# A change to a kernel

A Trainium2 kernel in raw Bass. Each change is traced through the code before it is run; then its result is given, and at the end why.

## The inputs

From the reference program:

~~~python
kernel_name = 'mk_lm_tower_d1_tok_ids768_r4_c03f96'
~~~

The reference program's inputs, by name, type and shape:

~~~text
x: int32 [8, 256]
mask_BS_f1_0: float32 [8, 256]
L0_tok_W3: float32 [64, 5, 3]
L0_tok_W5: float32 [64, 5, 5]
L0_tok_W7: float32 [64, 5, 7]
L0_tok_ln_gamma: float32 [192]
L0_tok_ln_beta: float32 [192]
L0_attn_Wq: float32 [192, 256]
L0_attn_Wk: float32 [192, 256]
L0_attn_Wv: float32 [192, 256]
L0_attn_Wo: float32 [256, 192]
L0_attn_Wg: float32 [192, 192]
L0_ffn_router_w: float32 [192, 8]
L0_ffn_w_gate: float32 [8, 192, 192]
L0_ffn_w_up: float32 [8, 192, 192]
L0_ffn_w_down: float32 [8, 192, 192]
L0_ffn_ws_gate: float32 [192, 768]
L0_ffn_ws_up: float32 [192, 768]
L0_ffn_ws_down: float32 [768, 192]
L0_ffn_sg_w: float32 [192, 1]
L0_ffn_sg_b: float32 [1]
~~~

## The kernel

This version passes the check below. Parts that the changes do not touch are left out, as marked.

~~~python
from contextlib import ExitStack
import concourse.bass as bass
import numpy as np
from concourse import mybir
F32 = mybir.dt.float32
F32R = mybir.dt.float32r
I32 = mybir.dt.int32
U32 = mybir.dt.uint32
ALU = mybir.AluOpType
AX = mybir.AxisListType
ACT = mybir.ActivationFunctionType
AX = mybir.AxisListType
P = 128
B, S, D = 8, 256, 192
TILES = B * S // P
GROUPS = 4
GT = TILES // GROUPS
GN = GT * P
HALF = TILES // 2
# ... lines 20 to 23 left out
EXPERTS, HID = 8, 192
# ... lines 25 to 27 left out
SHARED = 768
WARM = 12
SECOND = (4, 5)
HTILES = SHARED // P
CHUNK = 2 * HID
CHUNKS = EXPERTS + 2 * SHARED // CHUNK
ROUTER = 32
WIN_LO = 64
UROWS = WIN_LO + WIN
def pieces(xt, blocks, cols, tok):
    for a, b in ((0, 0), (0, 1), (1, 0), (2, 2), (2, 3)):
        yield xt[:, a, tok], blocks[:, b, cols]
def tower(nc, windows, classes, conv_w, tok_mask, gamma, beta, w_qk, w_vg, w_o, ident_in, w_gu, w_dn, w_sdn,
          w_router, gate_bias, counting, out):
    ctx = ExitStack()
    with ctx:
# ... lines 44 to 49 left out
        bank = [ctx.enter_context(nc.psum_tensor(f"bank{i}", [P, 512], F32)) for i in range(8)]
        h = sb("h", [P, TILES, D])
        ident = sb("ident", [P, P])
# ... lines 53 to 64 left out
        below, steps = count[:, 0:P], count[:, P:P + TILES]
# ... lines 66 to 88 left out
        xn = sa("xn", [P, GT, D])
        xt = sa("xt", [P, 3, GN], F32R)
# ... lines 91 to 109 left out
        x3 = sb("x3", [P, TILES, D + 1])
        x3t = sb("x3t", [P, 3, B * S], F32R)
        hid = sb("hid", [P, HTILES, GN])
        sg = sb("sg", [P, 2, GN])
        wdn = sb("wdn", [P, EXPERTS, 2, D])
        wsdn = sb("wsdn", [P, HTILES, D])
# ... lines 116 to 166 left out
        s_T = sem("s_T")
        s_hi = sem("s_hi")
        s_lo = sem("s_lo")
# ... lines 170 to 196 left out
        s_T3 = sem("s_T3")
        s_hi3 = sem("s_hi3")
# ... lines 199 to 211 left out
        s_scat = [[sem(f"s_scat{k}{half}") for half in range(2)] for k in range(2)]
# ... lines 213 to 219 left out
        s_sdn = sem("s_sdn")
        s_shr = sem("s_shr")
# ... lines 222 to 233 left out
        s_back = [sem(f"s_back{g}") for g in range(GROUPS)]
# ... lines 235 to 250 left out
        def _(sp):
            sp.dma_start(cls[:, :], classes).then_inc(s_cls, 16)
            sp.dma_start(ids[:, 0, :], windows[:, 0:GN]).then_inc(s_win0, 16)
            sp.dma_start(msk[:, :], tok_mask).then_inc(s_msk, 16)
            sp.dma_start(gam[:, :], gamma).then_inc(s_gb, 16)
            sp.dma_start(bet[:, :], beta).then_inc(s_gb, 16)
            sp.dma_start(ident[:, :], ident_in).then_inc(s_idn, 16)
            sp.dma_start(raw_qk, w_qk).then_inc(s_aw, 16)
            sp.dma_start(raw_vg, w_vg).then_inc(s_aw, 16)
            sp.dma_start(wo[:, :, :], w_o).then_inc(s_idn, 16)
            sp.dma_start(ids[:, 1, :], windows[:, GN:2 * GN]).then_inc(s_win, 16)
            sp.dma_start(count[:, :], counting).then_inc(s_cst, 16)
            sp.dma_start(raw_r[:, :, :], w_router).then_inc(s_cst, 16)
            sp.dma_start(gb[:, :], gate_bias).then_inc(s_cst, 16)
            sp.wait_ge(s_const, 1)
            sp.dma_start(sorted_x.rearrange("(s p) d -> p s d", p=P),
                         zero[:, :].unsqueeze(1).to_broadcast([P, SLOTS, D + 1])).then_inc(s_zx, 16)
            sp.wait_ge(s_wlo, 2)
            for g in range(GROUPS):
                if g in (1, 2):
                    sp.wait_ge(s_oh, g)
                    sp.wait_ge(s_win, 16 * g)
                    sp.dma_start(ids[:, (g + 1) % 2, :], windows[:, (g + 1) * GN:(g + 2) * GN]).then_inc(s_win, 16)
                for j in range(LANES):
                    if g:
                        sp.wait_ge(s_glo, LANES * (g - 1) + j + 1)
                    sp.dma_start(stage[:, j, :, :], w_gu[:, LANES * g + j, :, :]).then_inc(s_wst[j], 16)
            sp.wait_ge(s_pv, 8 * GROUPS)
            sp.dma_start(wsdn[:, :, :], w_sdn).then_inc(s_wsdn, 16)
            sp.dma_start(wdn[:, :, :, :], w_dn).then_inc(s_wdn, 16)
            def load(i, odd):
                for j in range(LANES):
                    sp.dma_start(xs[:, odd, j, :], sorted_x[bass.ds((i * LANES + j) * P, P), :]
                                 ).then_inc(s_xl[odd * LANES + j], 16)
            for k in range(2):
                for half in range(2):
                    sp.wait_ge(s_scat[k][half], 16 * HALF)
            load(0, 0)
            load(1, 1)
            sp.wait_ge(s_kept, 1)
            load(2, 0)
            with sp.Fori(0, (ROUNDS - 3) // 2) as n:
                for k in range(2):
                    sp.wait_ge(s_kept, 2 * n + k + 2)
                    load(2 * n + k + 3, 1 - k)
            for odd in range(2):
                sp.wait_ge(s_st[odd], 16 * LANES * ((ROUNDS + 1 - odd) // 2))
            for g in range(GROUPS):
                for k in range(2):
                    row = 1 + (k * GROUPS + g) * GN
                    sp.dma_start(back[k][:, g * GT:(g + 1) * GT, :],
# ... lines 302 to 308 stand in the diff
        def _(pool):
            pool.memset(zero[:, :], 0.0).then_inc(s_const, 1)
            pool.memset(half_neg[:, :], -0.5).then_inc(s_const, 1)
            pool.memset(qz[:, :, :], 0.0).then_inc(s_const, 1)
            def rsqrt(k, g):
                pool.wait_ge(s_ve[k], g + 1)
                out = rstd[:, k, :] if k < 2 else rstd3[:, bass.ds(g * GT, GT)]
                var = var_eps[:, k, :] if k < 2 else var_eps3[:, bass.ds(g * GT, GT)]
                pool.tensor_tensor(out, var, half_neg[:, :], ALU.pow).then_inc(s_rs[k], 1)
            def affine(g, n):
                wait_apart(pool, s_ev, 8 * g + n + 1)
                diag = sT[:, n % 4, :].rearrange("p (b q) -> p b q", q=P)[:, 0::2, :]
                pool.affine_select(out=diag, in_=diag, compare_op=ALU.is_ge, fill=0.0, base=0,
                                   pattern=[[0, 2], [1, P]], channel_multiplier=-1).then_inc(s_mask, 1)
            def low_chunk(g, j):
                pool.wait_ge(s_ghi, LANES * g + j + 1)
                at = bass.ds((LANES * g + j) * CHUNK, CHUNK)
                pool.tensor_tensor(wgu[:, 1::2, at], stage[:, j, :, :], wgu[:, 0::2, at].bitcast(F32),
                                   ALU.subtract).then_inc(s_glo, 1)
            def attention(g, before, more):
                if before:
# ... lines 330 to 343 left out
                if before and more:
# ... lines 345 to 350 left out
            pool.tensor_tensor(wvg[:, 1::2, :], raw_vg, wvg[:, 0::2, :].bitcast(F32), ALU.subtract).then_inc(s_wlo, 1)
            rsqrt(1, 0)
            attention(0, False, True)
            with pool.Fori(1, GROUPS - 1) as g:
                attention(g, True, True)
            attention(GROUPS - 1, True, False)
            low_chunk(GROUPS - 1, 2)
            rsqrt(2, GROUPS - 1)
            pool.wait_ge(s_zx, 16)
            for k in range(2):
                pool.wait_ge(s_pos, k + 1)
                for t in range(TILES):
                    half = t // HALF
                    if k == 0:
                        pool.wait_ge(s_no, 1)
                    elif t % HALF == 0:
                        pool.wait_ge(s_no, 2 + half)
                    pool.indirect_dma_start(out=sorted_x, out_offset=bass.IndirectOffsetOnAxis(
                        ap=pos[:, k, t:t + 1].bitcast(U32), axis=0), in_=x3[:, t, :], in_offset=None,
                        bounds_check=SLOTS * P - 1, oob_is_err=True).then_inc(s_scat[k][half], 16)
            def store(i, odd):
                wait_apart(pool, s_dest, i + 1)
                for j in range(LANES):
                    wait_apart(pool, s_ys, LANES * i + j + 1)
                    pool.indirect_dma_start(out=routed, out_offset=bass.IndirectOffsetOnAxis(
                        ap=dest[:, odd, j:j + 1].bitcast(U32), axis=0), in_=ys[:, odd, j, :], in_offset=None,
                        bounds_check=2 * (TILES + LANES) * P, oob_is_err=True).then_inc(s_st[odd], 16)
            with pool.Fori(0, ROUNDS // 2) as n:
                for k in range(2):
                    store(2 * n + k, k)
            store(ROUNDS - 1, 0)
        @block.scalar
        def _(act):
            act.dma_start(cw[:, :], conv_w).then_inc(s_cw, 16)
            act.wait_ge(s_const, 1)
            act.activation(rstd3[:, 0:1], zero[:, 0:1], ACT.Exp)
            def embed(g):
                for t in range(GT):
                    if t % 2 == 0:
                        act.wait_ge(s_conv, 2 * g + t // 2 + 1)
# ... lines 391 to 398 stand in the diff
                    act.wait_ge(s_proj, 8 * g + m + 1)
                    wait(act, s_phi, 6 * g + (-2, 0, 1, 3)[m])
                    act.activation(xp1[:, m % 2, :], bank[2 + m % 2][:, :], ACT.Copy, bias=1.0).then_inc(s_act, 1)
                    act.activation(ex[:, m % 2, :], bank[2 + m % 2][:, :], ACT.Exp).then_inc(s_act, 1)
            def values_gates(g):
                for t in range(GT):
                    act.wait_ge(s_proj, 8 * g + 5 + t)
                    b = bank[2 + t % 2]
                    v = vp[:, t, :, :].rearrange("p (a b) c -> p a (b c)", b=2)
                    for odd in range(2):
                        act.activation(v[:, :, 3 * HD * odd:3 * HD * odd + HD],
                                       b[:, 0:256].rearrange("p (a b c) -> p a b c", a=2, b=2)[:, :, odd, :],
# ... lines 411 to 419 stand in the diff
                    act.wait_ge(s_sc, 8 * g + n + 1)
                    if n >= 4:
                        act.wait_ge(s_pv, 8 * g + n - 3)
                    act.activation(sT[:, n % 4, :], bank[4 + n % 2][:, 0:384], ACT.Copy).then_inc(s_ev, 1)
                    if n >= 3 and n % 2:
                        numerators(g, n // 2 - 1)
                    if n == 6 and more:
                        high(g + 1)
                    if n == 3 and not more:
                        high3(0)
                    if n in (1, 3, 5) and more or n == 1:
                        high_chunk(g, n // 2 if more else 2)
                    if n == 6 and not more:
                        high3(1)
                numerators(g, 3)
                if not more:
                    high3(2)
            def numerators(g, hd):
# ... lines 438 to 460 left out
            with act.Fori(1, GROUPS - 1) as g:
# ... lines 462 to 465 left out
            attention(GROUPS - 1, False)
# ... lines 467 to 471 left out
            def shared(g, first, behind):
                for m in range(first, behind):
                    act.wait_ge(s_sgu, HTILES * g + m + 1)
                    wait(act, s_hid, HTILES * g + m - 1)
# ... lines 476 to 481 left out
            high3(GROUPS - 1)
            shared(0, 4, 5)
            logits(GROUPS - 1)
# ... lines 485 to 487 left out
            shared(0, 5, HTILES)
            shared(1, 0, HTILES)
            shared(2, 0, HTILES)
# ... lines 491 to 502 left out
            def round_(i, odd, before, more):
# ... lines 504 to 508 left out
                if before:
# ... lines 510 to 521 left out
            shared(3, 0, HTILES)
        @block.vector
        def _(dve):
# ... lines 525 to 535 left out
                dve.wait_ge(s_mv[k], g * GT + GT)
                dve.tensor_scalar(var_eps[:, k, :] if k < 2 else var_eps3[:, bass.ds(g * GT, GT)], mv[:, k, :, 1], eps, None, ALU.add).then_inc(s_ve[k], 1)
                if k == 2:
                    dve.tensor_copy(mean3[:, bass.ds(g * GT, GT)], mv[:, k, :, 0]).then_inc(s_mean, 1)
            def embedding_norm(g, n):
                dve.wait_ge(s_rs[0], g + 1)
                for t in range(GT):
                    dve.scalar_tensor_tensor(out=emb[:, t, :], in0=emb[:, t, :], scalar=mv[:, 0, t, 0:1],
                                             in1=gam[:, :], op0=ALU.subtract, op1=ALU.mult).then_inc(s_gam, 1)
                for t in range(GT):
                    dve.wait_ge(s_gam, GT * g + t + 1)
                    dve.scalar_tensor_tensor(out=tile_of(h, g, t)[:, 0, :], in0=emb[:, t, :],
                                             scalar=rstd[:, 0, t:t + 1],
                                             in1=bet[:, :], op0=ALU.mult, op1=ALU.add).then_inc(s_h0, 1)
                wait_apart(dve, s_h0, GT * g + GT)
            def normed(g):
                dve.wait_ge(s_rs[1], g + 1)
                for t in range(GT):
# ... lines 554 to 561 stand in the diff
                for m in (2 * pair, 2 * pair + 1):
                    dve.wait_ge(s_act, 8 * g + 2 * m + 2)
                    parts = [(kphi[:, pair, :], slice(0, P))] if m % 2 == 0 else \
                        [(qz[0:HD, 2 * pair, :], slice(0, HD)), (qz[HD:P, 2 * pair + 1, :], slice(HD, P))]
                    for dst, r in parts:
                        dve.scalar_tensor_tensor(out=dst, in0=ex[r, m % 2, :], scalar=1.0, in1=xp1[r, m % 2, :],
                                                 op0=ALU.min, op1=ALU.max).then_inc(s_phi, 1)
            def reciprocals(g):
                dve.wait_ge(s_denT, g + 1)
                for odd in range(2):
                    dve.tensor_scalar(den[:, :, odd::2, 0],
                                      bank[4 + odd][:, 384:384 + 2 * GT].rearrange("p (t c) -> p t c", t=GT),
                                      1e-6, None, ALU.max).then_inc(s_den, 1)
                dve.wait_ge(s_den, 2 * g + 2)
                dve.reciprocal(rec[:, :, :, 0], den[:, :, :, 0]).then_inc(s_rec, 1)
                dve.wait_ge(s_rec, g + 1)
                dve.tensor_copy(recB[:, :, :, :], rec[:, :, :, :].to_broadcast([P, GT, HEADS, HD])).then_inc(s_recB, 1)
            def divide(g):
# ... lines 580 to 585 left out
            def gated(g):
                for t in range(GT):
                    dve.wait_ge(s_wo, 2 * g + t // 2 + 1)
                    b = bank[2 + t // 2]
                    gg = gate_of(g, t)[:, 0, :]
                    dve.scalar_tensor_tensor(out=gg, in0=gg, scalar=1.0,
                                             in1=b[:, (t % 2) * D:(t % 2 + 1) * D], op0=ALU.add,
                                             op1=ALU.mult).then_inc(s_wog, 1)
            def residual(g):
                for t in range(GT):
                    hh = tile_of(h, g, t)
                    dve.wait_ge(s_wog, 4 * g + t + 1)
                    dve.scalar_tensor_tensor(out=hh, in0=gate_of(g, t), scalar=0.5, in1=hh, op0=ALU.mult,
                                             op1=ALU.add).then_inc(s_res, 1)
            def normed3(g):
                dve.wait_ge(s_mean, g + 1)
                dve.wait_ge(s_rs[2], g + 1)
                for t in range(GT * g, GT * g + GT):
# ... lines 604 to 613 stand in the diff
                dve.wait_ge(s_lg, g + 1)
                dve.tensor_copy(lg[:, g * GT:(g + 1) * GT, :],
                                bank[7][:, 0:GT * ROUTER].rearrange("p (t c) -> p t c", t=GT)[:, :, 0:EXPERTS + 1]
                                ).then_inc(s_lgv, 1)
            def shared_hidden(g, m):
                dve.wait_ge(s_sg, HTILES * g + m + 1)
                dve.tensor_tensor(hid[:, m, :], bank[3 + 2 * (m % 2)][:, :], sg[:, m % 2, :],
                                  ALU.mult).then_inc(s_hid, 1)
            def attention(g, before, more):
                if more:
                    dve.wait_ge(s_win, 16 * g + 16)
                    make_onehot(g + 1)
                features(g, 0)
                if before:
                    reciprocals(g - 1)
                features(g, 1)
                if before:
                    divide(g - 1)
# ... lines 632 to 637 left out
                if before:
# ... lines 639 to 643 left out
                if before:
# ... lines 645 to 647 left out
                if before:
# ... lines 649 to 653 left out
            dve.tensor_tensor(cwr[WIN_LO:UROWS, :], cw[WIN_LO:UROWS, :], cwr[WIN_LO:UROWS, :].bitcast(F32),
                              ALU.subtract).then_inc(s_cwr, 1)
# ... lines 656 to 658 left out
            statistics(0, 0, lambda t: emb[:, t, :], 1e-12, s_emb)
            dve.wait_ge(s_gb, 32)
            embedding_norm(0, 0)
            statistics(1, 0, lambda t: tile_of(h, 0, t)[:, 0, :], 1e-5)
            dve.wait_ge(s_whi, 1)
            dve.tensor_tensor(wqk[:, 1::2, :], raw_qk[:, :, :], wqk[:, 0::2, :].bitcast(F32),
                              ALU.subtract).then_inc(s_wlo, 1)
            normed(0)
            low(0)
            dve.wait_ge(s_const, 5)
            attention(0, False, True)
            with dve.Fori(1, GROUPS - 1) as g:
                attention(g, True, True)
            dve.wait_ge(s_cst, 48)
            dve.tensor_copy(x3[:, :, D], token_no).then_inc(s_no, 1)
            dve.wait_ge(s_wr, 2)
            dve.tensor_tensor(wr[:, 1::2, :], raw_r[:, :, :], wr[:, 0::2, :].bitcast(F32), ALU.subtract).then_inc(s_wr, 1)
            attention(GROUPS - 1, True, False)
# ... lines 677 to 684 stand in the diff
            gated(GROUPS - 1)
            residual(GROUPS - 1)
            logits(1)
            dve.wait_ge(s_res, GT * GROUPS)
            statistics(2, GROUPS - 1, lambda t: tile_of(h, GROUPS - 1, t)[:, 0, :], 1e-5)
            shared_hidden(0, 1)
            dve.memset(run[:, :, :, :], 0.0).then_inc(s_clear, 1)
            dve.memset(ends[:, :, :], 0.0).then_inc(s_clear, 1)
            normed3(GROUPS - 1)
            shared_hidden(0, 2)
            logits(2)
            shared_hidden(0, 3)
            low3(GROUPS - 1)
            logits(GROUPS - 1)
            chain = [0]
            def step(ins):
                chain[0] += 1
                ins.then_inc(s_r, 1)
                dve.wait_ge(s_r, chain[0])
            all3 = [P, TILES, EXPERTS]
            def choose(k):
# ... lines 706 to 709 left out
                if k == 0:
                    shared_hidden(0, HTILES - 1)
                step(dve.tensor_tensor(pick[:, k, :, :], tmp[:, :, :], tmp2[:, :, 0:1].to_broadcast(all3), ALU.is_equal))
            dve.wait_ge(s_lgv, GROUPS)
            step(dve.tensor_reduce(best[:, 0, :, 0], lg[:, :, 0:EXPERTS], AX.X, ALU.max))
            dve.tensor_tensor(tmp[:, :, :], lg[:, :, 0:EXPERTS], best[:, 0, :, :].to_broadcast(all3),
                              ALU.subtract).then_inc(s_diff, 1)
# ... lines 717 to 735 left out
            step(dve.tensor_tensor(wide[:, :, :], total.unsqueeze(2).to_broadcast(wide3),
                                   steps.unsqueeze(1).to_broadcast(wide3), ALU.is_gt))
# ... lines 738 to 744 left out
            step(dve.tensor_tensor(tmp[:, :, :], bank[0][:, 0:P].rearrange("p (t e) -> p t e", t=TILES), tmp[:, :, :],
                                   ALU.add))
            for k in range(2):
                step(dve.tensor_tensor(tmp2[:, :, :], tmp[:, :, :], pick[:, k, :, :], ALU.mult))
                step(dve.tensor_reduce(pos_f[:, k, :], tmp2[:, :, :], AX.X, ALU.add))
                dve.tensor_copy(pos[:, k, :], pos_f[:, k, :]).then_inc(s_pos, 1)
            dve.wait_ge(s_sdn, 2)
            shared_hidden(1, 0)
            slot3 = [1, SLOTS, EXPERTS]
            step(dve.tensor_tensor(at_slot[:, :, :], slot_no[0:1, :].unsqueeze(2).to_broadcast(slot3),
                                   ends[0:1, 1, 4:].unsqueeze(1).to_broadcast(slot3), ALU.is_ge))
            step(dve.tensor_reduce(expert_f[:, :, 0], at_slot[:, :, :], AX.X, ALU.add))
            dve.tensor_scalar(expert[:, :], expert_f[:, :, 0], float(EXPERTS - 1), None, ALU.min).then_inc(s_eid, 1)
            shared_hidden(1, 1)
            step(dve.tensor_scalar(alpha[:, 0, :], one[:, :, 0], 0.5, 0.5, ALU.mult, ALU.add))
            step(dve.tensor_scalar(alpha[:, 1, :], alpha[:, 0, :], -1.0, 1.0, ALU.mult, ALU.add))
            step(dve.tensor_tensor(tmp2[:, :, 1], best[:, 0, :, 0], best[:, 1, :, 0], ALU.add))
            step(dve.reciprocal(tmp2[:, :, 2], tmp2[:, :, 1]))
# ... lines 763 to 772 stand in the diff
                                             op1=ALU.add).then_inc(s_shr, 1)
            def second_rows(half):
                dve.wait_ge(s_scat[0][half], 16 * HALF)
                no = x3[:, half * HALF:(half + 1) * HALF, D]
                dve.tensor_scalar(no, no, float(TILES * P), None, ALU.add).then_inc(s_no, 1)
# ... lines 778 to 787 stand in the diff
                dve.wait_ge(s_xhi, 2 * i + 2)
                dve.scalar_tensor_tensor(out=pad[:, :], in0=xs[:, odd, :, D], scalar=0.0,
                                         in1=spare[:, odd * LANES:(odd + 1) * LANES], op0=ALU.is_equal,
                                         op1=ALU.mult).then_inc(s_pad, 1)
                dve.tensor_tensor(xst[:, 1, :], bank[0][:, 0:LANES * P], xst[:, 0, :].bitcast(F32),
                                  ALU.subtract).then_inc(s_xlo, 1)
                dve.tensor_tensor(xst[D1:P, 2, :], bank[1][0:D1, 0:LANES * P], xst[0:D1, 2, :].bitcast(F32),
                                  ALU.subtract).then_inc(s_xlo, 1)
                dve.wait_ge(s_pad, i + 1)
                dve.tensor_tensor(dest_f[:, odd, :], pad[:, :], xs[:, odd, :, D], ALU.add).then_inc(s_kept, 1)
            def round_(i, more, odd, before):
                for j in range(LANES):
                    dve.wait_ge(s_si, LANES * i + j + 1)
                    dve.tensor_tensor(hs[:, j, :], bank[2 + j][:, HID:2 * HID], sgs[:, j, :],
                                      ALU.mult).then_inc(s_hs, 1)
                dve.wait_ge(s_kept, i + 1)
                if not isinstance(before, int) or before:
                    dve.wait_ge(s_st[odd], 16 * LANES * before)
                dve.tensor_copy(dest[:, odd, :], dest_f[:, odd, :]).then_inc(s_dest, 1)
# ... lines 807 to 814 stand in the diff
                    round_(2 * n + k, True, k, n)
            round_(ROUNDS - 1, False, 0, ROUNDS // 2)
            def add_routed(tiles):
                for k in range(2):
                    for t in tiles:
                        if k == 0:
                            dve.wait_ge(s_back[t // GT], 32)
                        else:
                            dve.wait_ge(s_sum[0], t + 1)
                        dve.scalar_tensor_tensor(out=h[:, t, :], in0=back[k][:, t, :], scalar=gates[:, k, t:t + 1],
                                                 in1=h[:, t, :], op0=ALU.mult, op1=ALU.add).then_inc(s_sum[k], 1)
            for m in range(HTILES):
                shared_hidden(3, m)
                if m in (3, 4):
                    add_routed(range(2 * m - 6, 2 * m - 4))
# ... lines 830 to 836 stand in the diff
                pe.wait_ge(s_oh, g + 1)
                wait(pe, s_lo, 2 * g)
                for t in range(GT):
                    mm = pe.matmul(bank[t // 2][:, (t % 2) * D:(t % 2 + 1) * D], onehot[:, t * P:(t + 1) * P],
                                   cwr[:, :], start=True, stop=True)
                    if t % 2:
                        mm.then_inc(s_conv, 1)
# ... lines 844 to 850 stand in the diff
            def scores(g, n):
                hd, b = n // 2, n % 2
                if n >= 2:
                    pe.wait_ge(s_ev, 8 * g + n - 1)
                if n % 4 == 0:
                    pe.wait_ge(s_phi, 6 * g + (3 if n == 0 else 6))
                for kt in range(2):
                    o = b * S + kt * P
                    mm = pe.matmul(bank[4 + n % 2][:, kt * S:kt * S + S - kt * P], kphi[:, hd // 2, o:o + P],
                                   qz[:, hd, o:b * S + S], start=True, stop=True)
                mm.then_inc(s_sc, 1)
            def weighted(g, n):
                hd, b = n // 2, n % 2
                if b == 0:
                    wait(pe, s_nd, 4 * g + hd - 1)
                pe.wait_ge(s_mask, 8 * g + n + 1)
                for kt in range(2):
                    mm = pe.matmul(bank[6 + hd % 2][:, b * S + kt * P:b * S + S], vp[:, 2 * b + kt, hd, :],
                                   sT[:, n % 4, kt * S:kt * S + S - kt * P], start=kt == 0, stop=kt == 1)
                mm.then_inc(s_pv, 1)
            def denominators(g):
                for hd in range(HEADS):
                    wait_apart(pe, s_nd, 4 * g + hd + 1)
                    r = HD if hd % 2 == 0 else 0
                    for t in range(GT):
                        c = 384 + 2 * t + hd // 2
                        mm = pe.transpose(bank[4 + hd % 2][:, c:c + 1], numden[r:r + 1, hd, t * P:(t + 1) * P],
                                          ident[r:r + 1, r:r + 1])
                mm.then_inc(s_denT, 1)
            def spread(g):
                pe.wait_ge(s_recB, g + 1)
                for pair in range(2):
                    for t in range(GT):
                        mm = pe.transpose(bank[4 + pair][:, t * P:(t + 1) * P],
                                          recB[:, t, 2 * pair:2 * pair + 2, :].rearrange("p h c -> p (h c)"), ident[:, :])
                    mm.then_inc(s_recT, 1)
            def keys_queries(g, pair):
                if pair == 0:
                    pe.wait_ge(s_hi, 2 * g + 1)
                for m in (2 * pair, 2 * pair + 1):
# ... lines 891 to 894 left out
                    for k, (x, w) in enumerate(pieces(xt, wqk, slice(m * P, (m + 1) * P), slice(0, GN))):
                        if m == 0 and k in (2, 3):
                            pe.wait_ge(s_lo, 2 * g + k - 1)
                        mm = pe.matmul(bank[2 + m % 2][:, :], w, x, start=k == 0, stop=k == 4)
                    mm.then_inc(s_proj, 1)
            def values_gates(g):
                for t in range(GT):
                    if t < 2:
                        pe.wait_ge(s_act, 8 * g + 6 + 2 * t)
                    else:
                        pe.wait_ge(s_vg, 12 * g + 3 * t - 3)
                    for k, (x, w) in enumerate(pieces(xt, wvg, slice(0, 448), slice(t * P, (t + 1) * P))):
                        mm = pe.matmul(bank[2 + t % 2][:, 0:448], x, w, start=k == 0, stop=k == 4)
                    mm.then_inc(s_proj, 1)
            def output(g, last):
                pe.wait_ge(s_nrm, 4 * g + 4)
                for t in range(GT):
                    if t % 2 == 0 and not last:
                        pe.wait_ge(s_vg, 12 * (g + 1) + (9, 12)[t // 2])
                    for k in range(2):
                        mm = pe.matmul(bank[2 + t // 2][:, (t % 2) * D:(t % 2 + 1) * D], oT[:, k, t * P:(t + 1) * P],
                                       wo[:, k, :], start=k == 0, stop=k == 1)
                    if t % 2:
                        mm.then_inc(s_wo, 1)
            def transposes3(g):
# ... lines 920 to 926 stand in the diff
            def router(g):
                pe.wait_ge(s_lo3, 2 * g + 2)
                wait(pe, s_lgc, g)
                for k, (x, w) in enumerate(pieces(x3t, wr, slice(0, ROUTER), slice(g * GN, (g + 1) * GN))):
                    mm = pe.matmul(bank[6][0:ROUTER, :], w, x, start=k == 0, stop=k == 4)
                mm.then_inc(s_lgT, 1)
            def logits(g):
                pe.wait_ge(s_lgc, g + 1)
                wait(pe, s_lgv, g)
                for t in range(GT):
                    mm = pe.transpose(bank[7][:, t * ROUTER:(t + 1) * ROUTER], lgT[:, g % 2, t * P:(t + 1) * P],
                                      ident[0:ROUTER, 0:ROUTER])
                mm.then_inc(s_lg, 1)
            def counts():
                pe.wait_ge(s_taken, 1)
                m = taken[:, :, :].rearrange("p t e -> p (t e)")
                pe.matmul(bank[0][:, 0:P], below, m, start=True, stop=True)
                pe.matmul(bank[0][:, P:2 * P], ones[:, :], m, start=True, stop=True).then_inc(s_cnt, 1)
            def shared_up(g, m):
                if not isinstance(g, int) or g or m >= 2:
                    pe.wait_ge(s_hid, HTILES * g + m - 1)
                for k in range(2):
                    c = EXPERTS * CHUNK + k * SHARED + m * P
# ... lines 950 to 962 stand in the diff
                    elif n == 0:
                        pe.wait_ge(s_hid, HTILES * g + HTILES - 1)
                    mm = pe.matmul(bank[6 + t // 2][:, (t % 2) * D:(t % 2 + 1) * D], hid[:, m, t * P:(t + 1) * P],
                                   wsdn[:, m, :], start=m == 0, stop=m == HTILES - 1)
                mm.then_inc(s_sdn, 1)
            def attention(g, before, more):
                keys_queries(g, 0)
                if before:
                    denominators(g - 1)
                keys_queries(g, 1)
                if more:
                    embed(g + 1)
                if before:
                    spread(g - 1)
                values_gates(g)
                if before:
                    output(g - 1, False)
                for n in range(8):
# ... lines 981 to 995 left out
                pe.matmul(bank[7][:, 0:D], zero[:, 0:P], zero[:, 0:D], start=True, stop=True)
            pe.wait_ge(s_idn, 32)
            transposes(0)
            pe.wait_ge(s_wlo, 2)
            pe.wait_ge(s_const, 5)
            attention(0, False, True)
            with pe.Fori(1, GROUPS - 1) as g:
                attention(g, True, True)
            attention(GROUPS - 1, True, False)
            def experts_of(i, rounds):
                n = rounds * LANES
                _, es = nc.values_load_multi_w_load_instructions(
                    expert[0:1, bass.ds(LANES * i, n)], engines=(mybir.EngineType.PE,), min_val=0, max_val=EXPERTS - 1,
                    skip_runtime_bounds_check_because="VectorE limits it to EXPERTS - 1, and a count is not negative")
                return [es[k:k + LANES] for k in range(0, n, LANES)]
            transposes3(2)
            pe.wait_ge(s_wr, 3)
            pe.wait_ge(s_nd, HEADS * GROUPS - 1)
# ... lines 1014 to 1022 stand in the diff
            output(GROUPS - 1, True)
            logits(1)
            shared_up(0, 1)
            pe.wait_ge(s_wog, TILES)
            shared_up(0, 2)
            logits(2)
            shared_up(0, 3)
            transposes3(GROUPS - 1)
            shared_up(0, 4)
            router(GROUPS - 1)
            logits(GROUPS - 1)
# ... lines 1034 to 1050 stand in the diff
            def rows(i, odd, pair):
                for j in range(LANES):
                    pe.wait_ge(s_xl[odd * LANES + j], 16 * pair + 16)
                for j in range(LANES):
                    pe.transpose(bank[0][:, j * P:(j + 1) * P], xs[:, odd, j, 0:P], ident[:, :])
                for j in range(LANES):
                    mm = pe.transpose(bank[1][0:D1, j * P:(j + 1) * P], xs[:, odd, j, P:D], ident[:, :])
                mm.then_inc(s_xT, 1)
            def up(i, j, e):
                if j == 0:
                    pe.wait_ge(s_xlo, 2 * i + 2)
                if not isinstance(i, int) or i:
                    if j == 2:
                        pe.wait_ge(s_ys, LANES * (i - 1))
                for n, (x, w) in enumerate(pieces(xst, wgu, bass.ds(e * CHUNK, CHUNK), slice(j * P, (j + 1) * P))):
                    mm = pe.matmul(bank[2 + j][:, 0:CHUNK], x, w, start=n == 0, stop=n == 4)
                mm.then_inc(s_gu, 1)
            def turn(i):
                for j in range(LANES):
                    pe.wait_ge(s_hs, LANES * i + j + 1)
                    pe.transpose(bank[5][:, j * P:(j + 1) * P], hs[:, j, 0:P], ident[:, :])
                    mm = pe.transpose(bank[6][0:HID - P, j * P:(j + 1) * P], hs[:, j, P:HID], ident[:, :])
                mm.then_inc(s_hT, 1)
            def down(i, more, es):
                for j in range(LANES):
                    if j == 0:
                        pe.wait_ge(s_hTc, 2 * i + 2)
                    if j == 2 and more:
                        pe.wait_ge(s_hs, LANES * (i + 1) + 3)
                    for k, r in ((0, P), (1, HID - P)):
                        mm = pe.matmul(down_bank(j), hsT[0:r, k, j * P:(j + 1) * P],
                                       wdn[0:r, bass.ds(es[j], 1), k, :].rearrange("p a d -> p (a d)"), start=k == 0, stop=k == 1)
                    mm.then_inc(s_dn, 1)
            def round_(i, es, before, more, odd, pair):
                up(i, 0, es[0])
                up(i, 1, es[1])
# ... lines 1087 to 1098 stand in the diff
                round_(2 * n + 2, e2, e1, True, 1, n + 1)
            e0, e1, e2 = experts_of(ROUNDS - 3, 3)
            round_(ROUNDS - 2, e1, e0, True, 0, (ROUNDS - 1) // 2)
            round_(ROUNDS - 1, e2, e1, False, 0, 0)
            down(ROUNDS - 1, False, e2)
            for m in range(HTILES):
# ... lines 1105 to 1112 stand in the diff
    padded = np.full((B, S + 2 * half), -1, x.dtype)
    padded[:, half:half + S] = x
    windows = np.stack([padded[:, k:k + S].reshape(-1) for k in range(TAPS) for _ in range(CLS)])
    conv = np.zeros((TAPS, CLS, D), W3.dtype)
    for n, w in enumerate((W3, W5, W7)):
        k = w.shape[2]
        conv[half - k // 2:half + k // 2 + 1, :, 64 * n:64 * n + 64] = w.transpose(2, 1, 0)
    classes = np.zeros((P, 1), np.float32)
    for lo in (0, WIN_LO):
        classes[lo:lo + WIN, 0] = np.tile(np.arange(CLS), TAPS)
    def doubled(w, pad):
        return np.concatenate([w, np.full((WIN_LO - WIN, w.shape[1]), pad, w.dtype), w])
    def twice(w):
        return np.ascontiguousarray(np.stack([w[:P], np.concatenate([w[P:], w[P:]])], axis=1))
    qk = np.concatenate([Wk[:, :P], Wq[:, :P], Wk[:, P:], Wq[:, P:]], axis=1)
    vg = np.concatenate([Wv, Wg], axis=1)
    gu = np.concatenate([w_gate, w_up], axis=2).transpose(1, 0, 2).reshape(D, EXPERTS * CHUNK)
    gu = np.concatenate([gu, ws_gate, ws_up], axis=1)
# ... lines 1131 to 1141 left out
    return {
# ... lines 1143 to 1150 left out
        "w_dn": dn, "w_sdn": np.ascontiguousarray(ws_down.reshape(HTILES, P, D).transpose(1, 0, 2)),
# ... lines 1152 to 1170 left out
~~~

## The check

Each version is built for the chip and then run in the instruction-level simulator with its race detector on. The run must end, and the outputs must be finite and agree with the reference within bounds. A version can fail by a data race, a semaphore race, a deadlock, NaN or inf, wrong values, a read of memory that it has not written, or a refusal by the build. The simulator fills memory that was never written with NaN and refuses most reads of bytes that still belong to an earlier tile.

## Change 1, to the kernel above

~~~diff
--- before.py
+++ after.py
@@ -302,7 +302,7 @@
                                  routed[row:row + GN, :].rearrange("(t p) d -> p t d", p=P)).then_inc(s_back[g], 16)
             for t in range(TILES):
                 sp.wait_ge(s_sum[1], t + 1)
-                sp.wait_ge(s_shr, t + 1)
+                sp.wait_ge(s_shr, t + 1 if t >= TILES - GT else (t // GT + 1) * GT)
                 sp.dma_start(out[:, t * D:(t + 1) * D], h[:, t, :]).then_inc(s_out, 16)
             sp.wait_ge(s_out, 16 * TILES)
         @block.gpsimd
@@ -391,8 +391,9 @@
                     act.activation(emb[:, t, :], bank[t // 2][:, (t % 2) * D:(t % 2 + 1) * D], ACT.Copy,
                                    scale=msk[:, bass.ds(g * GT + t, 1)]).then_inc(s_emb, 1)
             def high(g):
-                act.wait_ge(s_T, g + 1)
+                act.wait_ge(s_T, 2 * g + 1)
                 act.activation(xt[:, 0, :], bank[0][:, :], ACT.Copy).then_inc(s_hi, 1)
+                act.wait_ge(s_T, 2 * g + 2)
                 act.activation(xt[0:D1, 2, :], bank[1][0:D1, :], ACT.Copy).then_inc(s_hi, 1)
             def feature_parts(g):
                 for m in range(4):
@@ -411,9 +412,10 @@
                                        ACT.Copy).then_inc(s_vg, 1)
                     act.activation(gate_of(g, t)[:, 0, :], b[:, 256:448], ACT.Tanh, scale=0.5).then_inc(s_vg, 1)
             def high3(g):
-                act.wait_ge(s_T3, g + 1)
+                act.wait_ge(s_T3, 2 * g + 1)
                 tok = slice(g * GN, (g + 1) * GN)
                 act.activation(x3t[:, 0, tok], bank[0][:, :], ACT.Copy).then_inc(s_hi3, 1)
+                act.wait_ge(s_T3, 2 * g + 2)
                 act.activation(x3t[0:D1, 2, tok], bank[1][0:D1, :], ACT.Copy).then_inc(s_hi3, 1)
             def heads(g, more):
                 for n in range(8):
@@ -554,8 +556,9 @@
                     dve.tensor_scalar(xn[:, t, :], tile_of(h, g, t)[:, 0, :], mv[:, 1, t, 0:1], rstd[:, 1, t:t + 1],
                                       ALU.subtract, ALU.mult).then_inc(s_xn, 1)
             def low(g):
+                dve.wait_ge(s_hi, 2 * g + 1)
+                dve.tensor_tensor(xt[:, 1, :], bank[0][:, :], xt[:, 0, :].bitcast(F32), ALU.subtract).then_inc(s_lo, 1)
                 dve.wait_ge(s_hi, 2 * g + 2)
-                dve.tensor_tensor(xt[:, 1, :], bank[0][:, :], xt[:, 0, :].bitcast(F32), ALU.subtract).then_inc(s_lo, 1)
                 dve.tensor_tensor(xt[D1:P, 2, :], bank[1][0:D1, :], xt[0:D1, 2, :].bitcast(F32),
                                   ALU.subtract).then_inc(s_lo, 1)
             def features(g, pair):
@@ -604,10 +607,11 @@
                     dve.tensor_scalar(x3[:, t, 0:D], h[:, t, :], mean3[:, t:t + 1], rstd3[:, t:t + 1], ALU.subtract,
                                       ALU.mult).then_inc(s_x3, 1)
             def low3(g):
-                dve.wait_ge(s_hi3, 2 * g + 2)
+                dve.wait_ge(s_hi3, 2 * g + 1)
                 tok = slice(g * GN, (g + 1) * GN)
                 dve.tensor_tensor(x3t[:, 1, tok], bank[0][:, :], x3t[:, 0, tok].bitcast(F32),
                                   ALU.subtract).then_inc(s_lo3, 1)
+                dve.wait_ge(s_hi3, 2 * g + 2)
                 dve.tensor_tensor(x3t[D1:P, 2, tok], bank[1][0:D1, :], x3t[0:D1, 2, tok].bitcast(F32),
                                   ALU.subtract).then_inc(s_lo3, 1)
             def logits(g):
@@ -677,8 +681,8 @@
             low3(0)
             normed3(2)
             low3(1)
+            reciprocals(GROUPS - 1)
             low3(2)
-            reciprocals(GROUPS - 1)
             divide(GROUPS - 1)
             shared_hidden(0, 0)
             logits(0)
@@ -763,10 +767,9 @@
             step(dve.tensor_tensor(tmp2[:, :, 3], tmp2[:, :, 2], alpha[:, 1, :], ALU.mult))
             for k in range(2):
                 step(dve.tensor_tensor(gates[:, k, :], best[:, k, :, 0], tmp2[:, :, 3], ALU.mult))
-            def add_shared(g):
-                for t in range(GT):
-                    if t % 2 == 0:
-                        dve.wait_ge(s_sdn, 2 * g + (t // 2 + 1 if g == GROUPS - 1 else 2))
+            def add_shared(g, tiles, products):
+                dve.wait_ge(s_sdn, products)
+                for t in tiles:
                     n = GT * g + t
                     dve.scalar_tensor_tensor(out=h[:, n, :], in0=bank[6 + t // 2][:, (t % 2) * D:(t % 2 + 1) * D],
                                              scalar=alpha[:, 0, n:n + 1], in1=h[:, n, :], op0=ALU.mult,
@@ -778,10 +781,10 @@
             for m in range(2, HTILES):
                 shared_hidden(1, m)
                 if m == 2:
-                    add_shared(0)
+                    add_shared(0, range(GT), 2)
                 if m in SECOND:
                     second_rows(SECOND.index(m))
-            add_shared(1)
+            add_shared(1, range(GT), 4)
             for m in range(HTILES):
                 shared_hidden(2, m)
             def low_rows(i, odd):
@@ -807,8 +810,9 @@
                 if more:
                     low_rows(i + 1, 1 - odd)
             low_rows(0, 0)
-            add_shared(2)
+            add_shared(2, (0, 1, 2), 6)
             round_(0, True, 0, 0)
+            add_shared(2, (3,), 7)
             round_(1, True, 1, 0)
             with dve.Fori(1, ROUNDS // 2) as n:
                 for k in range(2):
@@ -830,7 +834,8 @@
             for g in range(1, GROUPS):
                 add_routed(range(g * GT, (g + 1) * GT))
             dve.wait_ge(s_sum[1], TILES)
-            add_shared(3)
+            add_shared(3, (0, 1), 8)
+            add_shared(3, (2, 3), 9)
         @block.tensor
         def _(pe):
             def embed(g):
@@ -844,7 +849,8 @@
             def transposes(g):
                 pe.wait_ge(s_xn, GT * g + GT)
                 for t in range(GT):
-                    pe.transpose(bank[0][:, t * P:(t + 1) * P], xn[:, t, 0:P], ident[:, :])
+                    mm = pe.transpose(bank[0][:, t * P:(t + 1) * P], xn[:, t, 0:P], ident[:, :])
+                mm.then_inc(s_T, 1)
                 for t in range(GT):
                     mm = pe.transpose(bank[1][0:D1, t * P:(t + 1) * P], xn[:, t, P:D], ident[:, :])
                 mm.then_inc(s_T, 1)
@@ -920,7 +926,8 @@
                 pe.wait_ge(s_x3, GT * g + GT)
                 wait(pe, s_lo3, 2 * g)
                 for t in range(GT):
-                    pe.transpose(bank[0][:, t * P:(t + 1) * P], x3[:, g * GT + t, 0:P], ident[:, :])
+                    mm = pe.transpose(bank[0][:, t * P:(t + 1) * P], x3[:, g * GT + t, 0:P], ident[:, :])
+                mm.then_inc(s_T3, 1)
                 for t in range(GT):
                     mm = pe.transpose(bank[1][0:D1, t * P:(t + 1) * P], x3[:, g * GT + t, P:D], ident[:, :])
                 mm.then_inc(s_T3, 1)
@@ -950,13 +957,12 @@
                     for n, (x, w) in enumerate(pieces(x3t, wgu, slice(c, c + P), bass.ds(g * GN, GN))):
                         mm = pe.matmul(bank[2 + 2 * (m % 2) + k][:, :], w, x, start=n == 0, stop=n == 4)
                 mm.then_inc(s_sgu, 1)
-            def shared_down(g, half):
-                if half == 0:
+            def shared_down(g, tiles):
+                if 0 in tiles:
                     wait(pe, s_shr, GT * g)
-                last = g == GROUPS - 1
-                pair = (2 * half, 2 * half + 1) if last else (half, half + 2)
-                steps = [(t, m) for t in pair for m in range(HTILES)] if last else \
-                    [(t, m) for ms in (range(HTILES - 1), (HTILES - 1,)) for t in pair for m in ms]
+                together = tiles[0] // 2 != tiles[-1] // 2
+                steps = [(t, m) for ms in (range(HTILES - 1), (HTILES - 1,)) for t in tiles for m in ms] \
+                    if together else [(t, m) for t in tiles for m in range(HTILES)]
                 for n, (t, m) in enumerate(steps):
                     if m == HTILES - 1:
                         pe.wait_ge(s_hid, HTILES * g + HTILES)
@@ -1014,9 +1020,9 @@
             router(0)
             denominators(GROUPS - 1)
             router(1)
+            spread(GROUPS - 1)
             pe.wait_ge(s_glo, CHUNKS)
             shared_up(0, 0)
-            spread(GROUPS - 1)
             logits(0)
             router(2)
             pe.wait_ge(s_hid, 1)
@@ -1034,17 +1040,17 @@
             shared_up(0, 5)
             pe.wait_ge(s_lgv, GROUPS)
             pe.wait_ge(s_wsdn, 16)
-            shared_down(0, 0)
+            shared_down(0, (0, 2))
             counts()
             shared_up(1, 0)
-            shared_down(0, 1)
+            shared_down(0, (1, 3))
             for m in range(1, HTILES):
                 shared_up(1, m)
-            shared_down(1, 0)
-            shared_down(1, 1)
+            shared_down(1, (0, 2))
+            shared_down(1, (1, 3))
             for m in range(HTILES):
                 shared_up(2, m)
-            shared_down(2, 0)
+            shared_down(2, (0, 2))
             pe.wait_ge(s_eid, 1)
             first, = experts_of(0, 1)
             pe.wait_ge(s_wdn, 16)
@@ -1087,12 +1093,16 @@
                 if more:
                     rows(i + 1, odd, pair)
                 up(i, 2, es[2])
+                if not before:
+                    pe.wait_ge(s_shr, 2 * GT + 3)
+                    shared_down(2, (3,))
                 if before:
                     down(i - 1, True, before)
                 turn(i)
             rows(0, 0, 0)
-            shared_down(2, 1)
+            shared_down(2, (1,))
             round_(0, first, None, True, 1, 0)
+            pe.wait_ge(s_shr, 3 * GT)
             with pe.Fori(0, (ROUNDS - 3) // 2) as n:
                 e0, e1, e2 = experts_of(2 * n, 3)
                 round_(2 * n + 1, e1, e0, True, 0, n + 1)
@@ -1105,8 +1115,8 @@
                 if m == 1:
                     pe.wait_ge(s_ys, SLOTS)
                 shared_up(3, m)
-            shared_down(3, 0)
-            shared_down(3, 1)
+            shared_down(3, (0, 1))
+            shared_down(3, (2, 3))
 def lay_out(x, mask, W3, W5, W7, gamma, beta, Wq, Wk, Wv, Wo, Wg, router_w, w_gate, w_up, w_down, ws_gate,
             ws_up, ws_down, sg_w, sg_b):
     half = TAPS // 2
~~~

### Trace

1. Hunks in order.
- sp out loop: `s_shr` threshold becomes 4, 8 or 12 for t < 12, and t + 1 for the rest.
- act `high`: `s_T` waits 2g+1 and 2g+2, banks 0/1, `xt`.
- act `high3`: the same with `s_T3`, `x3t`.
- dve `low` and `low3`: wait for the first half, subtract, wait for the second half.
- dve tail: `reciprocals(3)` moves before `low3(2)`; banks 4/5, `den`, `rec`, `recB`.
- `add_shared(g, tiles, products)`: explicit `s_sdn` counts; calls split for groups 2 and 3.
- pe `transposes`, `transposes3`: a second increment each.
- pe `shared_down(g, tiles)`: banks 6/7; group 2 is split (0,2), (1,), (3,).
- pe `spread(3)` moves before `shared_up(0, 0)`.
- pe `round_`: if not `before`, waits `s_shr` 11 and runs tile 3; after round 0 waits `s_shr` 12.

2. `s_T` counts. `transposes(g)` increments after the bank 0 block and after the bank 1 block, so group 0 gives 1, 2; group 1 gives 3, 4; group 3 gives 7, 8. `high(g)` waits 2g+1 before reading bank 0 and 2g+2 before bank 1: 1/2, 3/4, 7/8. The Trainium skill's TensorE page says matmuls start and complete in program order, so the increment on the last bank 0 transpose covers all four. `s_T3` gives the same numbers for groups 0 to 3. Both printed waiters were rewritten; whether an omitted line also waits on either semaphore cannot be seen.

3. Does the overlap share a bank? While PE writes bank 1, ACT reads bank 0. While ACT reads bank 1, DVE reads bank 0, because `low` first needs only `s_hi` 2g+1. DVE reads bank 1 after `s_hi` 2g+2, which the ACT copy of bank 1 increments on completion. For bank 0 the ACT copy has completed before DVE starts. At every moment each bank has one engine, so the PSUM page's collision rule is not met.

4. Can the earlier write to `xt[:, 0, :]` hit a reader of the previous group? `high(g+1)` starts after `s_T` 2g+3. PE raises this after all its earlier matmuls, those of `values_gates(g)` included. DVE's `low(g)` readers finished before `embed(g+1)`, by `wait(pe, s_lo, 2 * g)` called with g+1. For new consumers, `keys_queries` waits `s_hi` 2g+1 for slot 0, `s_lo` 2g+1 at k = 2 and 2g+2 at k = 3. The last one implies `s_hi` 2g+2, so both halves of slot 2 are present.

5. `xn` reuse: `normed(g+1)` follows `low(g)` on DVE, which waited `s_hi` 2g+2. That implies `s_T` 2g+2, so the transposes have finished reading. For `x3t`, slices are separate per group; `transposes3(g)` waits `s_lo3` 2g, which covers both banks' readers, and `router` waits 2g+2. This is sound.

6. Does `reciprocals(3)` before `low3(2)` with `spread(3)` earlier make a cycle? PE: `transposes3(2)`, `router(0)`, `denominators(3)`, `router(1)`, `spread(3)`, `shared_up(0, 0)`, `logits(0)`, `router(2)`. DVE: `low3(0)`, `normed3(2)`, `low3(1)`, `reciprocals(3)`, `low3(2)`, `divide(3)`. `transposes3(2)` needs `s_x3` 12 and `s_lo3` 4, both given before `reciprocals`. `router(0)` needs `s_lo3` 2. `denominators(3)` needs `s_nd` up to 16, and ACT's `numerators(3, 3)` stands ahead of `high3(2)`. Then `s_denT` 4 releases DVE, and `s_recB` 4 releases `spread`. `router(1)` needs `s_lo3` 4 and an `s_lgc` that follows `router(0)`. The exact ACT lines are left out, but the order of `router(1)`, `shared_up(0, 0)` and `logits(0)` among themselves is kept. `router(2)` needs `s_lo3` 6, from `low3(2)`, which needs only `high3(2)`. No edge comes back.

7. Banks 4/5 under `spread(3)`: columns 0:512 are overwritten. The denominators there were read before `s_recB` 4. The score copies on ACT precede the numerators and hence `s_nd` 16. Next writer is `shared_up(0, 1)`, after `output(3, True)` waited `s_nrm` 16, the end of `divide(3)`. `shared_up(0, 0)` uses banks 2 and 3, and `output` follows `pe.wait_ge(s_hid, 1)`. DVE's `divide(3)` stands before `shared_hidden(0, 0)` and needs only `spread`. It closes.

8. `s_sdn` counts, one increment per call: group 0 gives 1, 2; group 1 gives 3, 4; group 2 gives 5 for (0,2), 6 for (1,), 7 for (3,); group 3 gives 8, 9. DVE waits 2, 4, 6, 7, 8, 9, as well as the direct wait for 2 before `shared_hidden(1, 0)`. All agree. `hid` reuse: `shared_hidden(3, 0)` comes after `add_shared(2, (3,), 7)`, so PE has finished group 2's reads. Group 2's follow 4.

9. Steps inside `shared_down`. (0,2): 0 // 2 = 0 and 2 // 2 = 1, so `together` is true, with one open group in bank 6 and one in bank 7. (1,3) is alike. (1,), (3,), (0,1), (2,3) are not together: each tile runs m = 0..5 before the next. `start=m == 0` clears only written bits, as the PSUM page says; a finished tile's data stays. No two open groups share a bank. At n = 0, m = 0, the wait is `s_hid` 6g+5, at m = 5 it is 6g+6.

10. Group 2 tile 3 goes to bank 7, columns 192:384. Might DVE be reading tile 2 in bank 7? `add_shared(2, (0, 1, 2), 6)` brings `s_shr` to 4 + 4 + 3 = 11, and PE waits `2 * GT + 3` = 11. Tiles 0 and 1 in bank 6 are thus read before `turn(0)` writes there. `up(0, ·)` uses banks 2, 3, 4, and `rows` banks 0, 1.

11. Does that wait hang? DVE reaches it after `low_rows(0, 0)`, fed by `rows(0, 0, 0)` on PE, and needs `s_sdn` 6 from `shared_down(2, (1,))`, issued before round 0. PE's `up(0, 0)` needs `s_xlo` 2, given just before. DVE's `round_(0)` needs `s_si`, fed by `up(0, 0..2)`, all issued before PE's wait, and `low_rows(1)` needs `rows(1)`, also issued. PE then produces 7, `turn(0)`, and waits 12. DVE gives 12 after its `round_(0)`, which does not need round 1. No cycle.

12. `if not before`: round 0 passes None; every other call passes a list of three, so the block runs once and `s_sdn` is not disturbed in the loop. The `down_bank` definition is left out; if it names bank 7, `down(0)` runs in round 1, after `s_shr` 12.

13. Group 3: `shared_down(3, (0, 1))` waits `s_shr` 12 and writes bank 6; (2,3) writes bank 7 while DVE reads bank 6. Expert outputs were drained by `pe.wait_ge(s_ys, SLOTS)`. `h[:, 11]` written late by `add_shared` is ordered before `add_routed` through PE's `s_shr` 12 wait, later rounds, the stores and `s_back`.

14. sp: t = 0..3 wait 4, t = 8..11 wait 12, t = 12 waits 13, t = 15 waits 16. The total is 16 increments, all from DVE in order. `s_sum[1]` t+1 still guards the routed part.

15. Weighing: no fault appears in the printed lines. The riskiest new access is tile 3's product into bank 7 in round 0, closed by `pe.wait_ge(s_shr, 2 * GT + 3)` with a count of exactly 11. The remaining doubt is an unseen waiter on `s_T` or `s_T3`. The forecast is a pass.

Verdict before the run: it passes the check (chance of passing: 90 in 100).

### Result

The version passed the check.

## Why change 1 passed

A near version failed with a data race:

~~~text
PsumBankConflict: PSUM bank conflict (core 0): PE WRITE(bank7) and the earlier DVE READ(bank7) both use PSUM bank 7, partitions 0-31, and nothing orders them: the earlier instruction is DVE instruction #384 and engine PE is only synchronized with DVE instructions through #382.
[cut]
~~~

From that version to this one:

~~~diff
--- before.py
+++ after.py
@@ -1103,4 +1103,5 @@
             shared_down(2, (1,))
             round_(0, first, None, True, 1, 0)
+            pe.wait_ge(s_shr, 3 * GT)
             with pe.Fori(0, (ROUNDS - 3) // 2) as n:
                 e0, e1, e2 = experts_of(2 * n, 3)
~~~

The weak point is bank 7 at the end of round 0. `shared_down(2, (3,))` writes tile 3 there and DVE reads it in `add_shared(2, (3,), 7)`, its last work before round 1. The guard is `pe.wait_ge(s_shr, 3 * GT)`: the counts are 4 + 4 + 3 + 1 = 12, so PE enters the loop only after that read.

The near version lacks just this line. The message has PE writing bank 7 after DVE instruction #384 reads it, with PE synchronized only through #382. Likely #384 is the tile 3 read, and the write a product of `down(0)` in round 1; `down_bank` is left out. PE's earlier waits do not reach far enough. The s_shr 11 wait precedes tile 3's product. `s_xlo` in `up(1, 0)` covers only `low_rows(1)`, which DVE issues before the tile 3 read. In `down`, the `s_hs` wait that would cover it stands only at `j == 2`, after two lanes have been written.

The deciding rule is in the message and the PSUM page: two engines on one bank and quadrant must be ordered. The page says the hardware does not arbitrate: it raises an error, and data can be wrong. The near version on a chip was not run.

The trace in hindsight. Step 12 decided it, conditionally: if `down_bank` names bank 7, `down(0)` runs after `s_shr` 12. Step 11 shows that wait makes no cycle. Step 15 ranks the wait for 11 as the riskiest place; the near run shows that the wait for 12 carries weight of its own. Step 12 rests on the left-out `down_bank`, step 6 on left-out ACT lines, and step 4's order of `values_gates(g)` before the next transposes on left-out lines of `attention`. Step 2's doubt about an unseen waiter on `s_T` or `s_T3` is settled for the check by the pass.

To carry over. When a product and its drain are moved into a pipelined round, check each later writer of that PSUM bank, lane by lane, for a wait that covers the last drain, not merely the reads before the moved product.
